# A change to a kernel

A Trainium2 kernel in raw Bass. Each change is traced through the code before it is run; then its result is given, and at the end why.

## The inputs

From the reference program:

~~~python
kernel_name = 'mk_adj_resnorm_d1_adj_r2_b3974e'
_drawn_inputs = setup_inputs
def setup_inputs(seed: int=0):
    np.random.seed(seed)
    _w = jnp.asarray
    def _rec_inputs():
        import jax
        import jax.numpy as jnp
        _gk = jax.random.key(seed)
        x = -0.0002928 + 1 * jax.random.normal(jax.random.fold_in(_gk, 1), (2048, 512), jnp.float32)
        _w = (1.0 + jnp.arange(2048, dtype=jnp.float32)) ** (-0.5)
        _w = _w / _w.mean()
        _pij = jnp.clip(0.00195312 * _w[:, None] * _w[None, :], 0.0, 1.0)
        _a = jax.random.uniform(jax.random.fold_in(_gk, 2), (2048, 2048)) < _pij
        _af = _a.astype(jnp.float32)
        adj = _af
        return (x, adj)
    x, adj = _rec_inputs()
    def _L0_gnn_setup():
        import jax, jax.numpy as jnp
        import numpy as np
        N = 2048
        D_IN = 512
        H = 16
        DH = D_IN // H
        ALPHA = 0.2
        MASK_VAL = -65500.0
        key = jax.random.key(seed)
        ks = jax.random.split(key, 7)
        x = jax.random.normal(ks[0], (N, D_IN), dtype=jnp.float32)
        adj = jax.random.randint(ks[1], (N, N), 0, 2).astype(jnp.float32)
        s = 1.0 / np.sqrt(D_IN)
        W_seq = jax.random.normal(ks[2], (D_IN, D_IN), dtype=jnp.float32) * s
        a1 = jax.random.normal(ks[3], (DH,), dtype=jnp.float32) / np.sqrt(DH)
        a2 = jax.random.normal(ks[4], (DH,), dtype=jnp.float32) / np.sqrt(DH)
        W_out = jax.random.normal(ks[5], (D_IN, D_IN), dtype=jnp.float32) * s
        b_out = jax.random.normal(ks[6], (D_IN,), dtype=jnp.float32) * 0.01
        return {'x': x, 'adj': adj, 'W_seq': W_seq, 'a1': a1, 'a2': a2, 'W_out': W_out, 'b_out': b_out}
    _L0_gnn_all = _L0_gnn_setup()
    _L0_gnn_in = {k: v for k, v in _L0_gnn_all.items() if k in ('W_seq', 'a1', 'a2', 'W_out', 'b_out')}
    del _L0_gnn_all
    return {'x': x, 'adj': adj, 'L0_gnn_W_seq': _L0_gnn_in['W_seq'], 'L0_gnn_a1': _L0_gnn_in['a1'], 'L0_gnn_a2': _L0_gnn_in['a2'], 'L0_gnn_W_out': _L0_gnn_in['W_out'], 'L0_gnn_b_out': _L0_gnn_in['b_out']}
def setup_inputs(seed=0):
    import zlib
    import numpy as np
    out = dict(_drawn_inputs(seed))
    spreads = {}
    factors = {'L0_gnn_b_out': 7.183}
    for name, (base, spread) in spreads.items():
        noise = np.random.default_rng([zlib.crc32(name.encode()), seed]).standard_normal(out[name].shape)
        drawn = base * np.exp(spread * noise) if base else spread * noise
        out[name] = jnp.asarray(drawn.astype(out[name].dtype))
    for name, factor in factors.items():
        out[name] = (out[name] * factor).astype(out[name].dtype)
    return out
~~~

## The kernel

This version passes the check below. Parts that the changes do not touch are left out, as marked.

~~~python
from contextlib import ExitStack
import concourse.bass as bass
from concourse import mybir
F32 = mybir.dt.float32
F16 = mybir.dt.float16
U32 = mybir.dt.uint32
I8 = mybir.dt.int8
F8 = mybir.dt.float8e4
ALU = mybir.AluOpType
ACT = mybir.ActivationFunctionType
AX = mybir.AxisListType
P = 128
N, D, H, DH = 2048, 512, 16, 32
NT = N // P
KT = D // P
SLOPE = 0.2
EPS = 1e-5
HW = DH + 1
VW = 2 * HW
# ... lines 20 to 25 stand in the diff
GRP = 4
GROUPS = H // GRP
ITB = 3
BANKS = -(-NT // ITB)
FULL = NT // ITB * ITB
XS, STAGE = 6, 4
FIVE, SIX, SEVEN = (1, 4, 7, 10, 13), (1, 4, 6, 9, 11, 14), (1, 3, 6, 8, 10, 12, 14)
DVE_TILES = (SIX, SIX, SEVEN, SEVEN, SIX, SIX, SIX, FIVE, SIX, SIX, SIX, FIVE, SIX, SEVEN, SEVEN, SEVEN)
# ... lines 34 to 43 stand in the diff
def round_range(h):
    first = sum(ROUNDS[:h])
    return range(first, first + ROUNDS[h])
# ... lines 47 to 50 left out
def gat_kernel(nc, x, adj, W_seq, a1, a2, W_out, b_out, out):
    with ExitStack() as ctx:
        def sb(name, shape, dt):
            return ctx.enter_context(nc.sbuf_tensor(name, shape, dt))
        def sem(name):
            return ctx.enter_context(nc.semaphore(name))
        adj8 = sb("adj8", [P, NT, N], I8)
        Vp = sb("Vp", [P, H, NT, 2, VW], F16)
        acc = sb("acc", [P, NT, H * HW], F32)
        abc = sb("abc", [P, 2, N], F32)
        tring = sb("tring", [P, RING, N], I8)
        low = sb("low", [P, NT, VW], F32)
        cab = sb("cab", [P, GRP, NT, VW], F32)
        ab = sb("ab", [P, NT, 2 * H], F32)
        Es = sb("Es", [P, NT, 2, H], F32)
        xp = sb("xp", [P, NT, 2, HW], F32)
        vsc = sb("vsc", [P, H], F32)
        seq = acc[:].rearrange("p t (h c) -> p t h c", c=HW)
# ... lines 69 to 75 stand in the diff
        HV = NT * 2 * VW
        stage = flat[:, 0:2 * STAGE * N].bitcast(F32).rearrange("p (r n) -> p r n", r=STAGE)
        Wx = flat[:, 12 * HV:].bitcast(F32)[:, 0:2 * KT * WC].rearrange("p (k s c) -> p k s c", k=KT, s=2)
# ... lines 79 to 86 stand in the diff
        idh = flat[:, 15 * HV:15 * HV + P]
        deg = flat[:, 15 * HV + P:15 * HV + P + 4].bitcast(F32)
        noedge = flat[:, 15 * HV + P + 4:15 * HV + P + 8].bitcast(I8)
        a12_row = misc[0:1, 500:500 + 2 * DH]
        a12 = adj8[:, 0, 0:8 * DH].bitcast(F32)
        wtmp = [acc[:, (2 + r) * KT:(3 + r) * KT, 0:D].rearrange("p k (h d) -> p k h d", h=H) for r in range(2)]
        Wo_sb = abc[:, 0, :].rearrange("p (k n) -> p k n", k=KT)
        free = flat.bitcast(F32)
# ... lines 95 to 97 left out
        HID = 4
# ... lines 99 to 104 left out
        shift = free[:, 16 * D + 20:16 * D + 22]
        idl = free[:, 17 * D:17 * D + P]
        mhalf = free[:, 16 * D + 18:16 * D + 19]
# ... lines 108 to 116 stand in the diff
        adj_loaded = [sem(f"adj_loaded{r}") for r in range(STAGE)]
        ident0, ident, ident_l = sem("ident0"), sem("ident"), sem("ident_l")
        wa_prod, wa_ready = [sem("wa_prod1"), sem("wa_prod2")], sem("wa_ready")
        x_turned, x_copied, seq_made, ab_copied, seq_copied = (
            sem(s) for s in ("x_turned", "x_copied", "seq_made", "ab_copied", "seq_copied"))
# ... lines 122 to 130 stand in the diff
        abc_loaded = [sem("abc_loaded0"), sem("abc_loaded1")]
        above, u_ready, t_ready, t_free = sem("above"), sem("u_ready"), sem("t_ready"), sem("t_free")
        bank0_done, low_copied, joined = sem("bank0_done"), sem("low_copied"), sem("joined")
        adj_done, adj_copied, fin_step = sem("adj_done"), sem("adj_copied"), sem("fin_step")
        wo_loaded, bout_loaded = sem("wo_loaded"), sem("bout_loaded")
        xr_loaded = [sem("xr_loaded0"), sem("xr_loaded1")]
        stored = [sem("stored0"), sem("stored1")]
        den_inv, rden_ready, mhalf_set = sem("den_inv"), sem("rden_ready"), sem("mhalf_set")
        hid_ready, h_turned, h_copied, z_made = (sem(s) for s in ("hid_ready", "h_turned", "h_copied", "z_made"))
        shift_ready, out_last = sem("shift_ready"), sem("out_last")
        z_ready, zneg_ready, e_ready, elu_ready, y_ready = (sem(s) for s in ("z_ready", "zneg_ready", "e_ready", "elu_ready", "y_ready"))
        stats_ready, mv_ready, v_eps, rstd_ready, out_ready = (sem(s) for s in ("stats_ready", "mv_ready", "v_eps", "rstd_ready", "out_ready"))
# ... lines 143 to 148 left out
        def slot(jt):
            return tring[:, jt, :]
        def slot_free(eng, h, jt):
# ... lines 152 to 158 stand in the diff
            if h == 0:
# ... lines 160 to 165 stand in the diff
                if t >= XS:
                    sp.wait_ge(x_turned, t - XS + 1)
                sp.dma_start(xs[:, t % XS, :], x_t(t)).then_inc(x_loaded[t % XS], 16)
            def load_adj(t):
                if t >= STAGE:
                    sp.wait_ge(adj_cast, t - STAGE + 1)
                sp.dma_start(stage[:, t % STAGE, :], adj_n[t // 2, t % 2]).then_inc(adj_loaded[t % STAGE], 16)
# ... lines 173 to 198 stand in the diff
            sp.dma_start(bout, b_out.rearrange("(o d) -> o d", o=1).partition_broadcast(P)).then_inc(bout_loaded, 16)
            for i in range(NT + 2):
                r = i % 2
                if i < NT:
                    if i >= 2:
                        sp.wait_ge(y_ready, i - 1)
                    sp.dma_start(xr[:, r, :], x_t(i)).then_inc(xr_loaded[r], 16)
                if i >= 2:
                    if i <= NT:
                        sp.wait_ge(out_ready, i - 1)
                    else:
                        sp.wait_ge(out_last, 1)
                    sp.dma_start(out_n[(i - 2) // 2, i % 2], ot[:, r, :]).then_inc(stored[r], 16)
            for q in range(2):
                sp.wait_ge(stored[q], 16 * NT // 2)
        @block.tensor
        def _(pe):
            pe.wait_ge(ident, 2)
            def turn_x(t):
                r = t % 2
                pe.wait_ge(x_loaded[t % XS], 16 * (t // XS + 1))
                if t >= 2:
                    pe.wait_ge(x_copied, t - 1)
# ... lines 222 to 239 stand in the diff
                if it >= 2:
                    pe.wait_ge(adj_ready[r], it // 2)
                for q in range(NT // 2):
# ... lines 243 to 293 stand in the diff
                    mm = pe.matmul(bank[b][:, c * 2 * VW:(c + 1) * 2 * VW],
                                   slot(jt)[:, it * P:(it + 1) * P].bitcast(F8), Vp[:, h, jt, :, :],
                                   start=(jt == 0 and c == 0), stop=(jt == NT - 1), skip_group_check=True)
                return mm
# ... lines 298 to 303 stand in the diff
                    for part in range(2):
                        mm = pe.matmul(bank[6 + s % 2][:, 0:GRP * HW], adj8[:, jt, it * P:(it + 1) * P].bitcast(F8),
                                       Vp[:, GRP * g:GRP * (g + 1), jt, part, HW:VW],
                                       start=(jt == 0 and part == 0), stop=(jt == NT - 1 and part == 1))
                mm.then_inc(adj_done, 1)
            for h in range(H):
                pe.wait_ge(v_ready, h + 2 if h > 0 else 1)
# ... lines 311 to 317 stand in the diff
                    if jt == MID_AT:
                        for s in round_range(h)[:MID[h]]:
                            adj_products(s)
                if h == H - 1:
                    for b in range(BANKS):
                        for jt in range(NT - LAST, NT):
                            if b == 0:
                                pe.wait_ge(t_ready, NT * h + jt + 1)
                            mm = mask_products(h, jt, range(b * ITB, min((b + 1) * ITB, NT)))
                        if b == 0:
                            mm.then_inc(bank0_done, 1)
                    mm.then_inc(t_free, LAST)
# ... lines 330 to 334 left out
            for i in range(NT + 1):
                if i < NT:
# ... lines 337 to 339 left out
                    for k in range(KT):
                        mm = pe.transpose(bank[6 + i % 2][:, k * P:(k + 1) * P], hid[:, i % HID, k * P:(k + 1) * P], idl)
                    mm.then_inc(h_turned, 1)
                if i >= 1:
# ... lines 344 to 349 left out
                    for k in range(KT):
                        mm = pe.matmul(bank[q], hT[:, q, k * P:(k + 1) * P], Wo_sb[:, k, :],
                                       start=(k == 0), stop=(k == KT - 1))
# ... lines 353 to 358 stand in the diff
                if t >= 2:
                    act.wait_ge(seq_made, t - 1)
                act.copy(xT[:, r, :], bank[r]).then_inc(x_copied, 1)
            def cast_adj(it):
# ... lines 363 to 366 left out
                act.activation(tring[:, it, :], stage[:, it % STAGE, :], ACT.Copy, bias=BASE, scale=EDGE,
                               accum_out=deg[:, r:r + 1]).then_inc(adj_cast, 1)
            def copy_adj(it):
                act.wait_ge(adj_turned, it + 1)
# ... lines 371 to 406 stand in the diff
            def copy_adj_sums(s):
                it, g = s % NT, s // NT
                act.wait_ge(adj_done, s + 1)
                act.activation(acc[:, it, GRP * HW * g:GRP * HW * (g + 1)], bank[6 + s % 2][:, 0:GRP * HW],
                               ACT.Copy).then_inc(adj_copied, 1)
            def by_bank(tiles):
                return sums[:, tiles.start // ITB:tiles.stop // ITB, 0:ITB * 2 * VW].rearrange("p b (c w) -> p b c w", c=ITB)
            def copy_low(tiles):
                for s in range(2):
                    if tiles.stop <= FULL:
                        into = low[:, tiles, s * HW:(s + 1) * HW].rearrange("p (b c) w -> p b c w", c=ITB)
                        made = by_bank(tiles)[:, :, :, VW + s * HW:VW + (s + 1) * HW]
                    else:
                        into, made = low[:, FULL, s * HW:(s + 1) * HW], bank[BANKS - 1][:, VW + s * HW:VW + (s + 1) * HW]
                    copied = act.activation(into, made, ACT.Copy, scale=1.0 / LO[s])
                return copied
            for h in range(H):
                row_loaded(act, h)
                among, behind = ([], []) if h == 0 else (list(round_range(h - 1)[:MID[h - 1]]), list(round_range(h - 1)[MID[h - 1]:]))
                for jt in range(NT):
                    if jt not in DVE_TILES[h]:
# ... lines 428 to 439 stand in the diff
                        copy_adj_sums(among.pop(0))
                    if h > 0 and jt == SUMS_AT[h]:
                        act.wait_ge(joined, h - 1)
                        act.wait_ge(t_free, NT * h)
                        copy_low(slice(0, FULL))
                        copy_low(slice(FULL, NT)).then_inc(low_copied, 1)
                    if h > 0 and jt >= ADJ_SUMS_AT[h] and behind:
                        copy_adj_sums(behind.pop(0))
                    for k, at in zip(SPLITS[h], HIGH_AT[h]):
                        if jt == at:
                            split_high(k)
            act.wait_ge(joined, H - 1)
            act.wait_ge(bank0_done, 1)
            copy_low(slice(0, ITB)).then_inc(low_copied, 1)
            act.wait_ge(t_free, NT * H)
            copy_low(slice(ITB, FULL))
            copy_low(slice(FULL, NT)).then_inc(low_copied, 1)
            def turn_hidden(i):
# ... lines 458 to 460 left out
                act.copy(hT[:, i % 2, :], bank[6 + i % 2]).then_inc(h_copied, 1)
            turn_hidden(0)
            turn_hidden(1)
            for i in range(NT):
# ... lines 465 to 468 left out
                act.activation(et[:, r, :], zt[:, r, :], ACT.Relu, scale=-1.0).then_inc(zneg_ready, 1)
                act.wait_ge(zneg_ready, i + 1)
                act.activation(et[:, r, :], et[:, r, :], ACT.Exp, scale=-1.0).then_inc(e_ready, 1)
                if i + 2 < NT:
                    turn_hidden(i + 2)
                if i >= 1:
# ... lines 475 to 477 left out
                    act.activation(ot[:, q, :], yt[:, q, :], ACT.Identity, bias=shift[:, q:q + 1],
                                   scale=rstd[:, q:q + 1]).then_inc(out_ready, 1)
        @block.vector
# ... lines 481 to 488 stand in the diff
                                  Wx[:, k, :, 0:half].rearrange("p s (h d) -> p s h d", d=DH),
                                  a12[:, 0:DH].unsqueeze(1).unsqueeze(1).to_broadcast([P, 2, H // 2, DH]), ALU.mult).then_inc(wa_prod[0], 1)
                for r in range(2):
                    dve.wait_ge(wa_prod[r], k + 1)
                    dve.tensor_reduce(Wx[:, k, r, half:WC], wtmp[r][:, k], AX.X, ALU.add).then_inc(wa_ready, 1)
            def fix_adj(it):
                r, rows = it % 2, tring[:, it, :].bitcast(U32)
                dve.wait_ge(adj_cast, it + 1)
                dve.tensor_scalar(noedge[:, 4 * r:4 * r + 4], deg[:, r:r + 1].to_broadcast([P, 4]), N * BASE, EDGE,
                                  ALU.is_equal, ALU.mult).then_inc(noedge_set, 1)
                dve.wait_ge(noedge_set, it + 1)
# ... lines 500 to 566 stand in the diff
            dve.wait_ge(e_scaled, 2)
            dve.wait_ge(scales_set, 1)
            dve.wait_ge(seq_copied, NT)
            def values(k, tiles=slice(0, NT)):
                n = tiles.stop - tiles.start
# ... lines 572 to 578 stand in the diff
                                                   in1=xp[:, tiles, s, :], op0=ALU.mult, op1=ALU.add)
                low.then_inc(v_ready, 1)
            def join(h, tiles):
                into, lo = cab[:, h % GRP, tiles, :], low[:, tiles, :]
                if tiles.stop <= FULL:
                    high = sums[:, tiles.start // ITB:tiles.stop // ITB, 0:ITB * 2 * VW].rearrange("p b (c w) -> p b c w", c=ITB)[:, :, :, 0:VW]
                    into, lo = (t.rearrange("p (b c) w -> p b c w", c=ITB) for t in (into, lo))
                else:
                    high, into, lo = bank[BANKS - 1][:, 0:VW], cab[:, h % GRP, FULL, :], low[:, FULL, :]
                return dve.tensor_tensor(into, lo, high, ALU.add)
            def finish(step, first, n, done, tiles=slice(0, NT)):
                nt, k = tiles.stop - tiles.start, first % GRP
                part = [cab[:, k:k + n, tiles, s * HW:(s + 1) * HW].rearrange("p h t c -> p t h c") for s in range(2)]
                acc_h, R = seq[:, tiles, first:first + n, :], ab[:, tiles, first:first + n]
# ... lines 593 to 595 left out
                if step == 1:
                    dve.wait_ge(r_out, 1)
                    dve.wait_ge(fin_step, 3 * done + 1)
                    dve.tensor_tensor(acc_h, acc_h, R.unsqueeze(3).to_broadcast([P, nt, n, HW]), ALU.mult).then_inc(fin_step, 1)
# ... lines 600 to 613 stand in the diff
                    if h == 0 and jt == 0:
                        for s in range(2):
                            dve.wait_ge(adj_ready[s], NT // 2)
                    if jt in DVE_TILES[h]:
                        dve.wait_ge(above, dve_count(h, jt))
                    else:
                        dve.wait_ge(u_ready, act_count(h, jt))
# ... lines 621 to 632 stand in the diff
                    if h > 0 and jt == SUMS_AT[h]:
                        dve.wait_ge(low_copied, h)
                        if h > GRP:
                            dve.wait_ge(fin_step, 3 * (h - GRP))
                        join(h - 1, slice(0, FULL))
                        join(h - 1, slice(FULL, NT)).then_inc(joined, 1)
                    for k, at in zip(SPLITS[h], LOW_AT[h]):
                        if jt == at:
                            split_low(k)
                    for k, at in zip(SPLITS[h], VALUES_AT[h]):
                        if jt == at:
                            dve.wait_ge(v_ready, k + 1)
                            values(k)
                    if h >= GRP and jt in FINISH_AT:
                        finish(FINISH_AT.index(jt), h - GRP, 1, h - GRP)
            def hidden(i):
                if i >= HID:
                    dve.wait_ge(h_turned, i - HID + 1)
                dve.tensor_tensor(hid[:, i % HID, :].rearrange("p (h d) -> p h d", h=H), seq[:, i, :, 0:DH],
                                  rden[:, i, :].unsqueeze(2).to_broadcast([P, H, DH]), ALU.mult).then_inc(hid_ready, 1)
            for part, tiles in enumerate((slice(0, ITB), slice(ITB, NT))):
                done = H - GRP + 2 * part
                dve.wait_ge(joined, H - 1)
                for step in range(3):
                    finish(step, H - GRP, GRP - 1, done, tiles)
                dve.wait_ge(low_copied, H + part)
                if part == 0:
                    join(H - 1, tiles).then_inc(joined, 1)
                else:
                    join(H - 1, slice(ITB, FULL))
                    join(H - 1, slice(FULL, NT)).then_inc(joined, 1)
# ... lines 664 to 667 left out
                dve.reciprocal(rden[:, tiles], seq[:, tiles, :, DH]).then_inc(den_inv, 1)
                dve.wait_ge(den_inv, 1 + part)
                dve.tensor_tensor(rden[:, tiles], rden[:, tiles], vsc[:].unsqueeze(1).to_broadcast([P, tiles.stop - tiles.start, H]),
                                  ALU.mult).then_inc(rden_ready, 1)
# ... lines 672 to 684 left out
            for i in range(NT):
                r = i % 2
                dve.wait_ge(z_made, i + 1)
                dve.tensor_tensor(zt[:, r, :], bank[r], bout, ALU.add).then_inc(z_ready, 1)
# ... lines 689 to 695 left out
                dve.scalar_tensor_tensor(out=yt[:, r, :], in0=zt[:, r, :], scalar=0.0, in1=et[:, r, :],
                                         op0=ALU.max, op1=ALU.add).then_inc(elu_ready, 1)
                dve.wait_ge(elu_ready, i + 1)
                dve.wait_ge(xr_loaded[r], 16 * (i // 2 + 1))
                dve.scalar_tensor_tensor(out=yt[:, r, :], in0=yt[:, r, :], scalar=-1.0, in1=xr[:, r, :],
                                         op0=ALU.add, op1=ALU.add).then_inc(y_ready, 1)
# ... lines 702 to 705 left out
            dve.tensor_scalar(ot[:, r, :], yt[:, r, :], mv[:, r, 0:1], rstd[:, r:r + 1],
                              ALU.subtract, ALU.mult).then_inc(out_last, 1)
        @block.gpsimd
        def _(pool):
            pool.memset(idf, 0.0).then_inc(ident0, 1)
            pool.memset(idh, 0.0).then_inc(ident0, 1)
            pool.wait_ge(ident0, 2)
# ... lines 713 to 725 stand in the diff
            pool.wait_ge(t_free, NT * (H - 2))
            pool.memset(idl, 0.0).then_inc(ident_l, 1)
# ... lines 728 to 731 left out
            def inverse_deviation(i):
# ... lines 733 to 736 left out
                pool.tensor_scalar(rstd[:, r:r + 1], mv[:, r, 1:2], EPS, None, ALU.add).then_inc(v_eps, 1)
                pool.wait_ge(v_eps, i + 1)
                pool.tensor_tensor(rstd[:, r:r + 1], rstd[:, r:r + 1], mhalf, ALU.pow).then_inc(rstd_ready, 1)
                if i < NT - 1:
                    pool.wait_ge(rstd_ready, i + 1)
                    pool.tensor_scalar(shift[:, r:r + 1], mv[:, r, 0:1], rstd[:, r:r + 1], -1.0, ALU.mult, ALU.mult).then_inc(shift_ready, 1)
# ... lines 743 to 746 left out
def kernel(**inputs):
# ... lines 748 to 753 left out
    for name in _INS:
        a = _np.ascontiguousarray(inputs[name])
        arrays[f"in_{name}_dram"] = a
        args.append(nc.dram_tensor(f"in_{name}_dram", a.shape, _mybir.dt.from_np(a.dtype), kind="ExternalInput").ap())
    args.append(nc.dram_tensor("out_0_dram", (N, D), F32, kind="ExternalOutput").ap())
# ... lines 759 to 761 left out
~~~

## The check

Each version is built for the chip and then run in the instruction-level simulator with its race detector on. The run must end, and the outputs must be finite and agree with the reference within bounds. A version can fail by a data race, a semaphore race, a deadlock, NaN or inf, wrong values, a read of memory that it has not written, or a refusal by the build. The simulator fills memory that was never written with NaN and refuses most reads of bytes that still belong to an earlier tile.

## Change 1, to the kernel above

~~~diff
--- before.py
+++ after.py
@@ -20,6 +20,7 @@
 LO = (2.0 ** 11, 1.0)
 TOP = 2.0 ** 13
 TINY = 2.0 ** -100
+EXPONENT = 0x7F800000
 EDGE = 56.0
 BASE = 64.0
 RING = NT
@@ -34,10 +35,12 @@
 MID, MID_AT = (0,) + (2,) * (H - 1), 7
 ROUNDS = (4, 4, 4, 4, 4, 4, 4, 4, 4, 4, 4, 4, 5, 5, 6, 0)
 SPLITS = ((1, 2, 3), (4,), (5,), (6,), (7,), (8,), (9,), (10,), (11,), (12,), (13,), (14,), (15,), (), (), ())
+PARTS = (slice(0, 4), slice(4, NT))
+SOON = 3 * N // 4
 SUMS_AT = (None, 1) + (4,) * (H - 2)
-VALUES_AT = ((0, 5, 10),) + ((1,),) * (H - 1)
-HIGH_AT = ((3, 8, 13),) + ((6,),) * (H - 1)
-LOW_AT = ((5, 10, 14),) + ((9,),) * (H - 1)
+VALUES_AT = ((3, 7, 11),) + ((1,),) * (H - 1)
+HIGH_AT = ((5, 9, 13),) + ((6,),) * (H - 1)
+LOW_AT = ((6, 10, 14),) + ((9,),) * (H - 1)
 ADJ_SUMS_AT = (None, 2) + (6,) * (H - 2)
 FINISH_AT = (11, 12, 13)
 LAST = 6
@@ -69,7 +72,7 @@
         rows = abc[:].rearrange("p r n -> p (r n)")
         xs = rows[:, 0:XS * D].rearrange("p (r n) -> p r n", r=XS)
         xT = rows[:, XS * D:(XS + 2) * D].rearrange("p (r n) -> p r n", r=2)
-        aT = abc[0:H, 1, :]
+        aT = abc[:, 1, 0:2 * P]
         half = D // 2
         WC = half + H
         flat = Vp[:].rearrange("p h t s c -> p (h t s c)")
@@ -79,8 +82,8 @@
         early = flat[:, 14 * HV + 256:15 * HV].bitcast(F32)
         nbs = early[:, 0:NT * H].rearrange("p (t h) -> p t h", t=NT)
         misc = early[:, NT * H:]
-        ones, mx, diag, mcol = misc[:, 0:P], misc[:, 128:160], misc[:, 160:192], misc[:, 192:193]
-        Mb, vinv = misc[:, 196:196 + 2 * H], misc[:, 228:228 + H]
+        ones, mx, most, mcol = misc[:, 0:P], misc[:, 128:160], misc[:, 160:192], misc[:, 192:193]
+        Mb, vinv = misc[:, 196:196 + H], misc[:, 228:228 + H]
         idf = misc[:, 372:372 + P]
         E = tring[:, NT - 1, :].bitcast(F32).rearrange("p (t s h) -> p t s h", t=NT, s=2)
         mxc = misc[:, 244:244 + 8 * H].rearrange("p (c k) -> p c k", c=4)
@@ -108,9 +111,9 @@
         sums = ctx.enter_context(nc.psum_tensor("sums", [P, BANKS, 512], F32))
         bank = [sums[:, k, :] for k in range(BANKS)]
         bank += [ctx.enter_context(nc.psum_tensor(f"bank{k}", [P, 512], F32))[:] for k in range(BANKS, 8)]
-        turned_a = (bank[0], bank[0], bank[1], bank[4])
-        spread_a = (bank[2], bank[0], bank[1], bank[4])
-        scratch = nc.dram_tensor("a_rows", [H, N], F32, kind="Internal")
+        row0_bank = (bank[0], bank[0], bank[1], bank[0])
+        Mps = bank[6][:, 2 * P:2 * P + 2 * H]
+        scratch = nc.dram_tensor("a_rows", [NT * H, P], F32, kind="Internal")
         w_loaded, a12_loaded = [sem(f"w_loaded{k}") for k in range(KT)], sem("a12_loaded")
         a12_spread, a12_copied = sem("a12_spread"), sem("a12_copied")
         x_loaded = [sem(f"x_loaded{r}") for r in range(XS)]
@@ -122,9 +125,9 @@
         adj_cast, noedge_set, adj_fixed, adj_turned = (sem(s) for s in ("adj_cast", "noedge_set", "adj_fixed", "adj_turned"))
         adj_ready = [sem("adj_ready0"), sem("adj_ready1")]
         a_turned, a_copied, row0_spread, row0_copied = (sem(s) for s in ("a_turned", "a_copied", "row0_spread", "row0_copied"))
-        a_stored = [sem(f"a_stored{c}") for c in range(4)]
-        ones_set, mx_part, mx_ready, mx_turned, mcol_ready, diag_ready, mx_spread, Mb_ready = (
-            sem(s) for s in ("ones_set", "mx_part", "mx_ready", "mx_turned", "mcol_ready", "diag_ready", "mx_spread", "Mb_ready"))
+        a_stored, most_ready = sem("a_stored"), sem("most_ready")
+        ones_set, mx_part, mx_ready, mx_turned, mcol_ready, mx_spread, Mb_ready = (
+            sem(s) for s in ("ones_set", "mx_part", "mx_ready", "mx_turned", "mcol_ready", "mx_spread", "Mb_ready"))
         e_in, e_out, r_sum, r_in, r_out = (sem(s) for s in ("e_in", "e_out", "r_sum", "r_in", "r_out"))
         vsc_step, scales_set, e_scaled = sem("vsc_step"), sem("scales_set"), sem("e_scaled")
         xp_made, high_made, v_ready = sem("xp_made"), sem("high_made"), sem("v_ready")
@@ -152,7 +155,9 @@
             if h > 0:
                 eng.wait_ge(t_free, NT * (h - 1) + jt + 1)
             else:
-                eng.wait_ge(adj_turned, NT)
+                eng.wait_ge(adj_turned, jt + 1)
+        def projected(t, columns):
+            return sums[:, 2 + t % 2:5 + t % 2:2, columns]
         def row(h):
             return abc[:, h % 2, :]
         def row_loaded(eng, h):
@@ -160,6 +165,8 @@
                 eng.wait_ge(row0_copied, 4)
             else:
                 eng.wait_ge(abc_loaded[h % 2], 16 * ((h + 1) // 2))
+        def load_w(eng, k):
+            eng.dma_start(Wx[:, k, :, 0:half], W_seq[k * P:(k + 1) * P, :].rearrange("p (s c) -> p s c", s=2)).then_inc(w_loaded[k], 16)
         @block.sync
         def _(sp):
             def load_x(t):
@@ -173,26 +180,24 @@
             load_x(0)
             for r, a in enumerate((a1, a2)):
                 sp.dma_start(a12_row[:, r * DH:(r + 1) * DH], a.rearrange("(o d) -> o d", o=1)).then_inc(a12_loaded, 16)
-            for k in range(KT):
-                sp.dma_start(Wx[:, k, :, 0:half], W_seq[k * P:(k + 1) * P, :].rearrange("p (s c) -> p s c", s=2)).then_inc(w_loaded[k], 16)
+            for k in range(1, KT, 2):
+                load_w(sp, k)
             for t in range(1, XS - 2):
                 load_x(t)
             for t in range(NT):
                 load_adj(t)
                 if t + XS - 2 < NT:
                     load_x(t + XS - 2)
-            for c in range(4):
-                sp.wait_ge(a_copied, c + 1)
-                sp.dma_start(scratch[:, c * 512:(c + 1) * 512], aT[:, c * 512:(c + 1) * 512]).then_inc(a_stored[c], 16)
-            for c in range(4):
-                sp.wait_ge(a_stored[c], 16)
-            sp.wait_ge(row0_spread, 4)
+            sp.wait_ge(a_copied, 1)
+            sp.dma_start(scratch.rearrange("(g p) n -> p g n", p=P), aT.rearrange("p (g n) -> p g n", n=P)).then_inc(a_stored, 16)
+            sp.wait_ge(a_stored, 16)
             for h in range(1, H):
                 if h == 1:
                     sp.wait_ge(seq_made, NT)
                 if h >= 2:
                     sp.wait_ge(t_ready, NT * (h - 1))
-                sp.dma_start(row(h), scratch[h:h + 1, :].partition_broadcast(P)).then_inc(abc_loaded[h % 2], 16)
+                sp.dma_start(row(h).rearrange("p (t n) -> p t n", n=P),
+                             scratch.rearrange("(t h) n -> h t n", h=H)[h].partition_broadcast(P)).then_inc(abc_loaded[h % 2], 16)
             sp.wait_ge(t_ready, NT * (H - 1))
             sp.dma_start(Wo_sb, W_out.rearrange("(k p) n -> p k n", p=P)).then_inc(wo_loaded, 16)
             sp.wait_ge(t_free, NT * (H - 2))
@@ -222,18 +227,20 @@
                 for k in range(KT):
                     mm = pe.transpose(bank[r][:, k * P:(k + 1) * P], xs[:, t % XS, k * P:(k + 1) * P], idf)
                 mm.then_inc(x_turned, 1)
-            def project(t):
+            def project(t, columns=slice(0, WC)):
                 r = t % 2
                 pe.wait_ge(x_copied, t + 1)
                 if t >= 2:
                     pe.wait_ge(seq_copied, t - 1)
                 for k in range(KT):
-                    if t == 0:
+                    if t == 0 and columns.start == 0:
+                        pe.wait_ge(w_loaded[k], 16)
+                    if t == 1:
                         pe.wait_ge(wa_ready, 2 * k + 2)
                     for s in range(2):
-                        mm = pe.matmul(bank[2 + 2 * s + r][:, 0:WC], xT[:, r, k * P:(k + 1) * P], Wx[:, k, s, :],
-                                       start=(k == 0), stop=(k == KT - 1))
-                mm.then_inc(seq_made, 1)
+                        mm = pe.matmul(bank[2 + 2 * s + r][:, columns], xT[:, r, k * P:(k + 1) * P], Wx[:, k, s, columns],
+                                       start=(k == 0 and columns.start == 0), stop=(k == KT - 1), skip_group_check=(t == 0))
+                return mm
             def turn_adj(it):
                 r = it % 2
                 pe.wait_ge(adj_fixed, it + 1)
@@ -243,51 +250,57 @@
                     mm = pe.transpose(bank[6 + r].bitcast(F16)[:, q * P:(q + 1) * P],
                                       tring[:, it, 2 * q * P:2 * (q + 1) * P].bitcast(F16), idh)
                 mm.then_inc(adj_turned, 1)
-            def turn_a(tiles):
+            def spread_row0(c, tiles):
                 for t in tiles:
-                    mm = pe.transpose(turned_a[t // 4][0:H, t % 4 * P:(t % 4 + 1) * P], ab[:, t, 0:H], idf)
+                    mm = pe.transpose(row0_bank[c][:, t % 4 * P:(t % 4 + 1) * P], ab[:, t, 0:1].to_broadcast([P, P]), idf)
                     if t % 4 == 3:
-                        mm.then_inc(a_turned, 1)
+                        mm.then_inc(row0_spread, 1)
             pe.wait_ge(ones_set, 1)
             pe.wait_ge(a12_loaded, 32)
             pe.matmul(bank[5][:, 0:2 * DH], ones[0:1, :], a12_row, start=True, stop=True).then_inc(a12_spread, 1)
             turn_x(0)
-            for t in range(NT - 2):
+            project(0, slice(0, half))
+            turn_x(1)
+            turn_x(2)
+            project(1)
+            project(0, slice(half, WC)).then_inc(seq_made, 2)
+            turn_adj(0)
+            turn_x(3)
+            project(2).then_inc(seq_made, 1)
+            turn_adj(1)
+            turn_adj(2)
+            for t in range(3, NT - 2):
                 turn_x(t + 1)
-                project(t)
+                project(t).then_inc(seq_made, 1)
                 turn_adj(t)
             turn_x(NT - 1)
             pe.wait_ge(x_copied, NT - 1)
-            turn_a(range(0, 4))
-            project(NT - 2)
+            pe.wait_ge(ab_copied, 12)
+            spread_row0(0, range(0, 4))
+            project(NT - 2).then_inc(seq_made, 1)
             turn_adj(NT - 2)
             turn_adj(NT - 1)
-            pe.wait_ge(a_copied, 1)
-            turn_a(range(4, 8))
+            pe.wait_ge(row0_copied, 1)
+            spread_row0(1, range(4, 8))
             pe.wait_ge(x_copied, NT)
-            turn_a(range(8, 12))
-            project(NT - 1)
-            def spread_row0(c):
-                pe.wait_ge(a_copied, c + 1)
-                pe.matmul(spread_a[c], ones[0:1, :], aT[0:1, c * 512:(c + 1) * 512], start=True, stop=True).then_inc(row0_spread, 1)
-            pe.wait_ge(seq_copied, NT - 1)
-            spread_row0(0)
-            turn_a(range(12, 15))
+            spread_row0(2, range(8, 12))
+            project(NT - 1).then_inc(seq_made, 1)
+            pe.wait_ge(row0_copied, 2)
+            pe.wait_ge(ab_copied, NT - 1)
+            spread_row0(3, range(12, 15))
             pe.wait_ge(ab_copied, NT)
-            turn_a(range(15, NT))
-            spread_row0(1)
+            spread_row0(3, range(15, NT))
             pe.wait_ge(mx_ready, 1)
             pe.wait_ge(adj_ready[0], NT // 2)
             pe.transpose(bank[6][0:2 * H, 0:P], mx, idf).then_inc(mx_turned, 1)
-            spread_row0(2)
-            pe.wait_ge(diag_ready, 1)
-            pe.matmul(bank[6][:, 0:2 * H], ones[0:2 * H, :], diag[0:2 * H, :], start=True, stop=True).then_inc(mx_spread, 1)
-            spread_row0(3)
+            pe.wait_ge(mcol_ready, 1)
+            pe.matmul(Mps, mcol[0:2 * H, :].to_broadcast([2 * H, P]), idf[0:2 * H, 0:2 * H], start=True, stop=True).then_inc(mx_spread, 1)
+            pe.wait_ge(adj_ready[1], NT // 2)
+            for g in range(2):
+                mm = pe.transpose(bank[7][:, g * P:(g + 1) * P], ab[:, 8 * g:8 * (g + 1), 0:H], idf)
+            mm.then_inc(a_turned, 1)
             pe.wait_ge(row0_copied, 4)
             pe.wait_ge(seq_copied, NT)
-            pe.wait_ge(Mb_ready, 1)
-            for s in range(2):
-                pe.wait_ge(adj_ready[s], NT // 2)
             def mask_products(h, jt, tiles):
                 for it in tiles:
                     b, c = it // ITB, it % ITB
@@ -298,6 +311,10 @@
             def adj_products(s):
                 it, g = s % NT, s // NT
                 pe.wait_ge(v_ready, GRP * (g + 1) + 1)
+                if s == 0:
+                    pe.wait_ge(Mb_ready, 1)
+                if s == 1:
+                    pe.wait_ge(a_copied, 1)
                 if s >= 2:
                     pe.wait_ge(adj_copied, s - 1)
                 for jt in range(NT):
@@ -311,7 +328,7 @@
                 if h > 0:
                     pe.wait_ge(joined, h)
                 for jt in range(NT if h < H - 1 else NT - LAST):
-                    if h == 0 and jt == NT // 2:
+                    if h == 0 and jt == PARTS[1].start:
                         pe.wait_ge(v_ready, 2)
                     pe.wait_ge(t_ready, NT * h + jt + 1)
                     mask_products(h, jt, range(NT)).then_inc(t_free, 1)
@@ -353,6 +370,8 @@
                     mm.then_inc(z_made, 1)
         @block.scalar
         def _(act):
+            for k in range(0, KT, 2):
+                load_w(act, k)
             def copy_x(t):
                 r = t % 2
                 act.wait_ge(x_turned, t + 1)
@@ -371,36 +390,36 @@
                 turned = bank[7].bitcast(I8).rearrange("p (q i s) -> p q s i", q=NT // 2, s=2)
                 act.activation(adj8[:].rearrange("p (q s) n -> p q s n", s=2)[:, :, :, it * P:(it + 1) * P],
                                turned, ACT.Copy, bias=-BASE).then_inc(adj_ready[1], 1)
-            def copy_a(c):
-                act.wait_ge(a_turned, c + 1)
-                act.copy(aT[:, c * 512:(c + 1) * 512], turned_a[c][0:H, :]).then_inc(a_copied, 1)
             def copy_row0(c):
                 act.wait_ge(row0_spread, c + 1)
-                act.copy(row(0)[:, c * 512:(c + 1) * 512], spread_a[c]).then_inc(row0_copied, 1)
+                act.copy(row(0)[:, c * 512:(c + 1) * 512], row0_bank[c]).then_inc(row0_copied, 1)
             copy_x(0)
             cast_adj(0)
             for t in range(NT - 1):
                 copy_x(t + 1)
                 if t == NT - 2:
-                    copy_a(0)
+                    copy_row0(0)
                 cast_adj(t + 1)
                 if t % 2 == 0 and t > 0:
                     copy_adj(t - 1)
-            copy_a(1)
-            copy_a(2)
-            copy_adj(NT - 1)
-            copy_row0(0)
-            copy_a(3)
             copy_row0(1)
             copy_row0(2)
+            copy_adj(NT - 1)
+            def sign(h, jt, columns=slice(0, N)):
+                return act.activation(slot(jt)[:, columns], row(h)[:, columns], ACT.Sign, bias=ab[:, jt, H + h:H + h + 1], scale=-1.0)
+            act.wait_ge(row0_copied, 3)
+            act.wait_ge(ab_copied, 1)
+            slot_free(act, 0, 0)
+            sign(0, 0, slice(0, SOON))
             copy_row0(3)
-            for n, heads in enumerate((slice(0, 1), slice(1, H))):
+            def factors(n, heads):
                 act.wait_ge(e_in, n + 1)
                 act.activation(E[:, :, 1, heads], E[:, :, 0, heads], ACT.Exp, scale=-SLOPE).then_inc(e_out, 1)
                 act.wait_ge(e_out, 2 * n + 1)
                 act.activation(E[:, :, 0, heads], E[:, :, 0, heads], ACT.Exp, scale=-1.0).then_inc(e_out, 1)
+            factors(0, slice(0, 1))
             def split_high(k, tiles=slice(0, NT)):
-                act.wait_ge(xp_made, k + 2 if k > 0 else tiles.stop // (NT // 2))
+                act.wait_ge(xp_made, k + 2 if k > 0 else 1 + PARTS.index(tiles))
                 for s in range(2):
                     high = act.activation(Vp[:, k, tiles, 0, s * HW:(s + 1) * HW], xp[:, tiles, s, :], ACT.Copy, scale=1.0 / LO[s])
                 high.then_inc(high_made, 1)
@@ -428,12 +447,15 @@
                         slot_free(act, h, jt)
                         if h == 0 and jt == NT - 1:
                             act.wait_ge(e_scaled, 4)
-                        act.activation(slot(jt), row(h), ACT.Sign, bias=ab[:, jt, H + h:H + h + 1],
-                                       scale=-1.0).then_inc(u_ready, 1)
+                        sign(h, jt, slice(SOON, N) if h == 0 and jt == 0 else slice(0, N)).then_inc(u_ready, 1)
                     if h == 0 and jt == 0:
-                        split_high(0, slice(0, NT // 2))
-                        split_high(0, slice(NT // 2, NT))
-                    if h == 0 and jt == 3:
+                        split_high(0, PARTS[0])
+                    if h == 0 and jt == 2:
+                        split_high(0, PARTS[1])
+                        factors(1, slice(1, H))
+                        act.wait_ge(a_turned, 1)
+                        act.copy(aT, bank[7][:, 0:2 * P]).then_inc(a_copied, 1)
+                    if h == 0 and jt == 5:
                         act.wait_ge(r_in, 1)
                         act.activation(ab[:, :, 0:H], ab[:, :, 0:H], ACT.Exp, scale=SLOPE - 1.0).then_inc(r_out, 1)
                     if h > 0 and jt < ADJ_SUMS_AT[h] and among:
@@ -481,8 +503,9 @@
         def _(dve):
             dve.memset(ones, 1.0).then_inc(ones_set, 1)
             dve.wait_ge(a12_spread, 1)
-            dve.tensor_copy(a12, bank[5][:, 0:2 * DH]).then_inc(a12_copied, 1)
-            dve.wait_ge(a12_copied, 1)
+            dve.tensor_copy(a12[:, 0:DH], bank[5][:, 0:DH]).then_inc(a12_copied, 1)
+            dve.tensor_scalar(a12[:, DH:2 * DH], bank[5][:, DH:2 * DH], -1.0, None, ALU.mult).then_inc(a12_copied, 1)
+            dve.wait_ge(a12_copied, 2)
             for k in range(KT):
                 dve.wait_ge(w_loaded[k], 16)
                 dve.tensor_tensor(wtmp[0][:, k].rearrange("p (s h) d -> p s h d", s=2),
@@ -500,67 +523,69 @@
                 dve.tensor_tensor(rows, rows, noedge[:, 4 * r:4 * r + 4].bitcast(U32).to_broadcast([P, N // 4]),
                                   ALU.bitwise_or).then_inc(adj_fixed, 1)
             def copy_ab(t):
-                r = t % 2
                 dve.wait_ge(seq_made, t + 1)
-                dve.tensor_copy(ab[:, t, 0:H], bank[2 + r][:, half:WC])
-                dve.tensor_scalar(ab[:, t, H:2 * H], bank[4 + r][:, half:WC], -1.0, None, ALU.mult).then_inc(ab_copied, 1)
-                for s in range(2):
-                    dve.tensor_reduce(nbs[:, t, s * H // 2:(s + 1) * H // 2],
-                                      bank[2 + 2 * s + r][:, 0:half].rearrange("p (h d) -> p h d", d=DH), AX.X, ALU.max,
-                                      apply_absolute_value=True).then_inc(mx_part, 1)
+                dve.tensor_copy(ab[:, t, :].rearrange("p (s h) -> p s h", s=2), projected(t, slice(half, WC))).then_inc(ab_copied, 1)
+                dve.tensor_reduce(nbs[:, t, :].rearrange("p (s h) -> p s h", s=2),
+                                  projected(t, slice(0, half)).rearrange("p s (h d) -> p s h d", d=DH), AX.X, ALU.max,
+                                  apply_absolute_value=True).then_inc(mx_part, 1)
             def copy_seq(t):
-                for s in range(2):
-                    copied = dve.tensor_copy(seq[:, t, s * H // 2:(s + 1) * H // 2, 0:DH],
-                                             bank[2 + 2 * s + t % 2][:, 0:half].rearrange("p (h d) -> p h d", d=DH))
-                copied.then_inc(seq_copied, 1)
-            def largest(c):
-                dve.wait_ge(ab_copied, 4 * c + 4)
-                dve.wait_ge(mx_part, 8 * c + 8 + 2 * c)
-                dve.tensor_reduce(mxc[:, c, 0:H], ab[:, 4 * c:4 * c + 4, H:2 * H].rearrange("p t h -> p h t"), AX.X, ALU.min,
+                dve.tensor_copy(seq[:, t, :, 0:DH].rearrange("p (s h) d -> p s h d", s=2),
+                                projected(t, slice(0, half)).rearrange("p s (h d) -> p s h d", d=DH)).then_inc(seq_copied, 1)
+            def largest(c, tiles):
+                dve.wait_ge(ab_copied, tiles.stop)
+                dve.wait_ge(mx_part, tiles.stop + 2 * c)
+                dve.tensor_reduce(mxc[:, c, 0:H], ab[:, tiles, H:2 * H].rearrange("p t h -> p h t"), AX.X, ALU.min,
                                   negate=True).then_inc(mx_part, 1)
-                dve.tensor_reduce(mxc[:, c, H:2 * H], nbs[:, 4 * c:4 * c + 4].rearrange("p t h -> p h t"), AX.X,
+                dve.tensor_reduce(mxc[:, c, H:2 * H], nbs[:, tiles].rearrange("p t h -> p h t"), AX.X,
                                   ALU.max).then_inc(mx_part, 1)
             def copy_adj(it):
                 dve.wait_ge(adj_turned, it + 1)
                 turned = bank[6].bitcast(I8).rearrange("p (q i s) -> p q s i", q=NT // 2, s=2)
                 dve.tensor_scalar(adj8[:].rearrange("p (q s) n -> p q s n", s=2)[:, :, :, it * P:(it + 1) * P],
                                   turned, -BASE, None, ALU.add).then_inc(adj_ready[0], 1)
+            def above_row(h, jt, columns=slice(0, N)):
+                return dve.tensor_scalar(slot(jt)[:, columns], row(h)[:, columns], ab[:, jt, H + h:H + h + 1], -1.0, ALU.is_gt, ALU.mult)
             fix_adj(0)
             for t in range(NT):
                 if t + 1 < NT:
                     fix_adj(t + 1)
                 if t % 2 == 1:
                     copy_adj(t - 1)
+                if t == NT - 1:
+                    dve.wait_ge(row0_copied, 3)
+                    slot_free(dve, 0, 1)
+                    above_row(0, 1, slice(0, SOON))
                 copy_ab(t)
                 if t < NT - 1:
                     copy_seq(t)
-                if t % 4 == 3:
-                    largest(t // 4)
-            dve.wait_ge(mx_part, 10 * (NT // 4))
-            dve.tensor_reduce(mx, mxc.rearrange("p c k -> p k c"), AX.X, ALU.max).then_inc(mx_ready, 1)
+                if t % 4 == 3 and t < NT - 1:
+                    largest(t // 4, slice(t - 3, t + 1))
+                if t == NT - 2:
+                    largest(3, slice(t - 2, t + 1))
+                    dve.wait_ge(mx_part, NT - 1 + 8)
+                    dve.tensor_reduce(most, mxc.rearrange("p c k -> p k c"), AX.X, ALU.max).then_inc(most_ready, 1)
+            dve.wait_ge(most_ready, 1)
+            dve.wait_ge(ab_copied, NT)
+            dve.scalar_tensor_tensor(out=mx[:, 0:H], in0=ab[:, NT - 1, H:2 * H], scalar=-1.0, in1=most[:, 0:H],
+                                     op0=ALU.mult, op1=ALU.max)
+            dve.wait_ge(mx_part, NT + 8)
+            dve.tensor_tensor(mx[:, H:2 * H], nbs[:, NT - 1, :], most[:, H:2 * H], ALU.max).then_inc(mx_ready, 1)
             copy_seq(NT - 1)
             dve.wait_ge(mx_turned, 1)
             dve.tensor_reduce(mcol[0:2 * H, :], bank[6][0:2 * H, 0:P], AX.X, ALU.max).then_inc(mcol_ready, 1)
-            dve.wait_ge(mcol_ready, 1)
-            dve.tensor_scalar(diag[0:2 * H, :], idf[0:2 * H, 0:2 * H], mcol[0:2 * H, :], None, ALU.mult).then_inc(diag_ready, 1)
             dve.wait_ge(mx_spread, 1)
-            dve.tensor_copy(Mb, bank[6][:, 0:2 * H]).then_inc(Mb_ready, 1)
-            dve.wait_ge(Mb_ready, 1)
-            Mrow = Mb[:, 0:H].unsqueeze(1).to_broadcast([P, NT, H])
-            for heads in (slice(0, 1), slice(1, H)):
-                dve.tensor_tensor(E[:, :, 0, heads], ab[:, :, H:2 * H][:, :, heads], Mrow[:, :, heads], ALU.add).then_inc(e_in, 1)
-            dve.tensor_scalar(vsc[:], Mb[:, H:2 * H], TINY, None, ALU.max).then_inc(vsc_step, 1)
+            dve.tensor_tensor(E[:, :, 0, 0:1], ab[:, :, H:H + 1], Mps[:, 0:1].unsqueeze(1).to_broadcast([P, NT, 1]), ALU.add).then_inc(e_in, 1)
+            dve.tensor_scalar(vsc[:], Mps[:, H:2 * H], TINY, None, ALU.max).then_inc(vsc_step, 1)
             dve.wait_ge(vsc_step, 1)
-            dve.tensor_scalar(vsc[:].bitcast(U32), vsc[:].bitcast(U32), 0x7F800000, None, ALU.bitwise_and).then_inc(vsc_step, 1)
-            dve.wait_ge(vsc_step, 2)
-            dve.reciprocal(vinv, vsc[:]).then_inc(vsc_step, 1)
+            dve.tensor_scalar(vinv.bitcast(U32), vsc[:].bitcast(U32), EXPONENT, EXPONENT, ALU.bitwise_and, ALU.bitwise_xor).then_inc(vsc_step, 1)
+            dve.tensor_scalar(vsc[:].bitcast(U32), vsc[:].bitcast(U32), EXPONENT, None, ALU.bitwise_and).then_inc(vsc_step, 1)
+            dve.tensor_copy(Mb, Mps[:, 0:H]).then_inc(Mb_ready, 1)
+            Mrow = Mb.unsqueeze(1).to_broadcast([P, NT, H])
             dve.wait_ge(vsc_step, 3)
-            dve.tensor_scalar(vinv, vinv, TOP, None, ALU.mult).then_inc(vsc_step, 1)
-            dve.wait_ge(vsc_step, 4)
             def scale_factors(n, heads):
                 dve.wait_ge(e_out, 2 * n + 2)
                 for s in range(2):
-                    dve.scalar_tensor_tensor(out=Es[:, :, s, heads], in0=E[:, :, s, heads], scalar=LO[s],
+                    dve.scalar_tensor_tensor(out=Es[:, :, s, heads], in0=E[:, :, s, heads], scalar=LO[s] * TOP / 2,
                                              in1=vinv[:, heads].unsqueeze(1).to_broadcast([P, NT, heads.stop - heads.start]),
                                              op0=ALU.mult, op1=ALU.mult).then_inc(e_scaled, 1)
             scale_factors(0, slice(0, 1))
@@ -572,7 +597,7 @@
                 dve.tensor_tensor(xp[:, tiles], seq[:, tiles, k, :].unsqueeze(2).to_broadcast([P, n, 2, HW]),
                                   Es[:, tiles, :, k:k + 1].to_broadcast([P, n, 2, HW]), ALU.mult).then_inc(xp_made, 1)
             def split_low(k, tiles=slice(0, NT)):
-                dve.wait_ge(high_made, k + 2 if k > 0 else tiles.stop // (NT // 2))
+                dve.wait_ge(high_made, k + 2 if k > 0 else 1 + PARTS.index(tiles))
                 for s in range(2):
                     low = dve.scalar_tensor_tensor(out=Vp[:, k, tiles, 1, s * HW:(s + 1) * HW],
                                                    in0=Vp[:, k, tiles, 0, s * HW:(s + 1) * HW], scalar=-LO[s],
@@ -600,14 +625,12 @@
                 if step == 2:
                     dve.wait_ge(fin_step, 3 * done + 2)
                     dve.tensor_tensor(acc_h, acc_h, part[0], ALU.add).then_inc(fin_step, 1)
-            for q in range(2):
-                values(0, slice(q * NT // 2, (q + 1) * NT // 2))
+            values(0, PARTS[0])
             for h in range(H):
                 row_loaded(dve, h)
                 def compare(jt):
                     slot_free(dve, h, jt)
-                    dve.tensor_scalar(slot(jt), row(h), ab[:, jt, H + h:H + h + 1], -1.0,
-                                      ALU.is_gt, ALU.mult).then_inc(above, 1)
+                    above_row(h, jt, slice(SOON, N) if h == 0 and jt == 1 else slice(0, N)).then_inc(above, 1)
                 for jt in range(NT):
                     if jt + 1 in DVE_TILES[h]:
                         compare(jt + 1)
@@ -621,12 +644,18 @@
                     words = slot(jt).bitcast(U32)
                     dve.tensor_tensor(words, adj8[:, jt, :].bitcast(U32), words, ALU.bitwise_and).then_inc(t_ready, 1)
                     if h == 0 and jt == 0:
-                        split_low(0, slice(0, NT // 2))
-                        split_low(0, slice(NT // 2, NT))
+                        split_low(0, PARTS[0])
+                    if h == 0 and jt == 1:
+                        values(0, PARTS[1])
+                        dve.wait_ge(Mb_ready, 1)
+                        dve.tensor_tensor(E[:, :, 0, 1:H], ab[:, :, H + 1:2 * H], Mrow[:, :, 1:H], ALU.add).then_inc(e_in, 1)
+                    if h == 0 and jt == 2:
+                        split_low(0, PARTS[1])
                         scale_factors(1, slice(1, H))
                         dve.wait_ge(e_scaled, 4)
                         dve.wait_ge(scales_set, 2)
-                        dve.wait_ge(a_turned, 4)
+                    if h == 0 and jt == 3:
+                        dve.wait_ge(a_turned, 1)
                         dve.tensor_tensor(ab[:, :, 0:H], ab[:, :, 0:H], Mrow, ALU.add).then_inc(r_sum, 1)
                         dve.wait_ge(r_sum, 1)
                         dve.tensor_scalar(ab[:, :, 0:H], ab[:, :, 0:H], 0.0, None, ALU.max).then_inc(r_in, 1)
@@ -713,13 +742,13 @@
             for t in (idf, idh):
                 pool.affine_select(out=t, in_=t, compare_op=ALU.not_equal, fill=1.0, base=0,
                                    pattern=[[-1, P]], channel_multiplier=1).then_inc(ident, 1)
-            pool.wait_ge(a12_copied, 1)
+            pool.wait_ge(a12_copied, 2)
             for k in range(KT):
                 pool.wait_ge(w_loaded[k], 16)
                 pool.tensor_tensor(wtmp[1][:, k].rearrange("p (s h) d -> p s h d", s=2),
                                    Wx[:, k, :, 0:half].rearrange("p s (h d) -> p s h d", d=DH),
                                    a12[:, DH:2 * DH].unsqueeze(1).unsqueeze(1).to_broadcast([P, 2, H // 2, DH]), ALU.mult).then_inc(wa_prod[1], 1)
-            pool.wait_ge(vsc_step, 2)
+            pool.wait_ge(vsc_step, 3)
             pool.wait_ge(seq_copied, NT)
             for heads in (slice(0, 1), slice(1, H)):
                 pool.tensor_copy(seq[:, :, heads, DH], vsc[:, heads].unsqueeze(1).to_broadcast([P, NT, heads.stop - heads.start])).then_inc(scales_set, 1)
~~~

### Trace

1. The diff in order.
- Constants: EXPONENT, PARTS (0:4, 4:16), SOON=1536; head 0's VALUES/HIGH/LOW schedules change.
- aT becomes `abc[:, 1, 0:2 * P]`; `diag` becomes `most`; Mb shrinks to H columns.
- PSUM: row0_bank = banks 0,0,1,0; Mps is bank 6, columns 256:288. DRAM scratch becomes [256,128].
- Semaphores: a_stored is single, most_ready is new, diag_ready is gone.
- slot_free for h=0 waits `adj_turned, jt + 1`. New helpers: `projected`, `load_w`.
- SP: W loads k=1,3; one aT store; permuted row loads. ACT loads k=0,2.
- PE: project(0) is split in columns; row 0 is spread by broadcast transposes; the mx spread and turn_a are rebuilt; waits move into adj_products.
- ACT and DVE: early partial sign/compare, factors, wide copies, split maximum, bitwise inverse, moved head-0 work. Pool: waits for a12_copied 2 and vsc_step 3.

2. Split project(0). The first call writes columns 0:256 of banks 2 and 4, with start at k=0. That clears the written bits of each whole bank. The second call writes 256:272 with start false: does it add stale data? Those columns have not been written since the clear, so k=0 overwrites and k=1..3 accumulate, which is the flag rule of the Trainium skill's PSUM page. In between, project(1) touches only banks 3 and 5, and turn_x uses 0 and 1. The attention columns of Wx are ready because project(1), earlier on PE, waited `wa_ready, 2 * k + 2` up to 8. The first call reads 0:half while DVE writes half:WC, so the bytes are disjoint. Bank 5's a12 was copied before any wa_ready.

3. Can xT[0] be overwritten before the second call? copy_x(2) waits `seq_made, 1`, and seq_made first rises, by 2, after that call. project(2) makes it 3. turn_x(2) needs x_copied 1 and turn_x(3) needs 2. turn_adj(2) needs adj_fixed 3 and adj_ready[0] 1; DVE gives both at t=1, with seq_made already 2 and ACT's cast_adj(2) following copy_x(2). No cycle. Middle trip t=7: project waits x_copied 8 and seq_copied 6, as before.

4. `projected(t)` is sums[2:5:2] or sums[3:6:2], so banks 2,4 or 3,5 of six. PE's next tile uses the other pair. The copies are [P,2,16] and [P,2,8,32] on both sides; the reduce gives [P,2,8]. The negated a12 half feeds Wx[:, k, 1, half:], so the ab sign is kept. Pool and DVE wait for both a12 copies.

5. Row 0. Transposing ab[:, t, 0:1] broadcast to [P,P] gives a[j] on every output partition. Spread 0 goes to bank 0 after x_copied 15. Spread 1 reuses bank 0 after row0_copied 1, spread 2 takes bank 1 after x_copied 16, and spread 3 takes bank 0 after row0_copied 2. Tiles 0 to 11 are covered by ab_copied 12, the others by 15 and 16. row0_spread reaches 4. The copies land on xs slots 0 to 3, after ACT's copy_x(15) waited x_turned 16; their last tiles 12 to 15 have been read.

6. Tail cycle? PE's turn_adj(15) needs cast 15, which on ACT follows copy_row0(0); that needs only spread 0, issued before it. DVE at t=15 waits row0_copied 3, which needs spreads 1 and 2 and no action of DVE at t=15. Spread 3 then needs ab_copied 16, which DVE reaches after its early compare. ACT's early sign waits only its own 3, ab_copied 1 and adj_turned 1. This closes without a loop.

7. Early writes to slots 0 and 1 follow the turns of tiles 0 and 1. They cover 0:1536 of row 0; the rest follows row0_copied 4. u_ready and above still tick once per tile, on the later half of an in-order engine. E occupies slot 15: DVE writes it after mx_spread, which follows turn_adj(15) in PE's program order. ACT's sign at jt=15 waits e_scaled 4.

8. Maximum. At t=3, 7, 11 the mx_part thresholds are 4, 10, 16. At t=14 there are 15 copies plus 6, meeting 21; then 23 gates `most`. After t=15 it is 24, matching NT+8. `most` gets its own semaphore. -ab is max'ed with most, so the last tile's sign is right. The layout holds: most 160:192, mcol 192, Mb 196:212, vinv 228:244, mxc 244:372, idf from 372.

9. mcol broadcast times the 32×32 identity gives mcol[n] everywhere. Bank 6's first read ends at mcol_ready before Mps is written. DVE instructions take one PSUM input each. Inverse: (bits & EXPONENT) ^ EXPONENT turns exponent e into 255-e, a value 2/2^(e-127); `LO[s] * TOP / 2` cancels the 2. e is at least 27 through TINY. vsc_step ends at 3, for DVE and Pool alike.

10. Are the lost Mb_ready waits needed before the mask products? Those use banks 0 to 5; row0_copied 4 and seq_copied 16 guard them. Bank 6 is guarded at s=0 by Mb_ready, bank 7 at s=1 by a_copied. Both adj_ready waits remain on PE before adj8 is used.

11. Head 0. values P0 makes xp_made 1; ACT's high at jt 0 and DVE's low make v_ready 1, and PE stops at jt=4 for 2. DVE jt=1 gives xp_made 2 and e_in 2; ACT jt=2 then makes high_made 2 and e_out 4; DVE jt=2 consumes both. values(1) at jt 3 needs v_ready 2. High and low for heads 1 to 3 at 5/6, 9/10, 13/14 need xp_made and high_made k+2. ACT jt=5 waits r_in from DVE jt=3, which waits a_turned before altering ab[0:H]; PE issues that turn before the mask products. No cycle.

12. Row scratch. The transpose of ab[:, 8g:8g+8, 0:H] puts (t',h) on partition 16t'+h. The store puts it at DRAM row 128g+16t'+h = 16t+h, and the load picks rows t*16+h as [16,128]. aT overlays xs slot 4, whose last tile is 10. The row(1) load waits a_stored 16 and seq_made 16, so the removed row0_spread wait has no reader left to protect.

13. Legality. The stationary operand with two free dims, the zero-step one, `scratch.rearrange` on a handle and `partition_broadcast` of a [16,128] pattern are new forms. Partitions stay in dim 0. The Trainium skill does not say how the builder treats them; no printed line contradicts them.

14. The forecast is a pass. The riskiest new access is the late-column project(0) over xT[0] and the cleared bits, closed by `project(0, slice(half, WC)).then_inc(seq_made, 2)` and the earlier start. The remaining doubt is a builder refusal of a new operand form.

Verdict before the run: it passes the check (chance of passing: 80 in 100).

### Result

The version was refused by the build.

~~~text
AssertionError: matmul: the stationary operand (lhsT) lowers to [[512, 128], [32, 8], [1, 16]], which must be a [K, M] pattern with exactly one free dimension (got 3 dims including the partition dim); slice or rearrange lhsT so its free dims merge (the compiler back end: "RHS AP can only have one free dimension")
  line 788, in kernel: gat_kernel(nc, *args)
  line 219, in gat_kernel: @block.tensor
  line 300, in _: mm = pe.transpose(bank[7][:, g * P:(g + 1) * P], ab[:, 8 * g:8 * (g + 1), 0:H], idf)
~~~

## Trying a fix

The message refuses `pe.transpose` on `ab[:, 8 * g:8 * (g + 1), 0:H]`. The transposed operand is the stationary one. A row of `ab` is 16·32 = 512 elements and a tile is 32 wide, so taking 16 of 32 columns from eight tiles leaves free dims [32, 8] and [1, 16], which cannot merge. Change 1 added this line; step 13 listed the form only as new. A repair can take one contiguous run of 128 columns. Four whole tiles, both halves, are such a run: 4·32 = 128. Four transposes then fill bank 7, and `aT`, the scratch, the row load and the copy must take 32 rows per tile. This needs no staging copy or semaphore. The broadcast stationaries have one free dim.

~~~diff
--- before.py
+++ after.py
@@ -73,5 +73,5 @@
         xs = rows[:, 0:XS * D].rearrange("p (r n) -> p r n", r=XS)
         xT = rows[:, XS * D:(XS + 2) * D].rearrange("p (r n) -> p r n", r=2)
-        aT = abc[:, 1, 0:2 * P]
+        aT = abc[:, 1, 0:4 * P]
         half = D // 2
         WC = half + H
@@ -114,5 +114,5 @@
         row0_bank = (bank[0], bank[0], bank[1], bank[0])
         Mps = bank[6][:, 2 * P:2 * P + 2 * H]
-        scratch = nc.dram_tensor("a_rows", [NT * H, P], F32, kind="Internal")
+        scratch = nc.dram_tensor("a_rows", [NT * 2 * H, P], F32, kind="Internal")
         w_loaded, a12_loaded = [sem(f"w_loaded{k}") for k in range(KT)], sem("a12_loaded")
         a12_spread, a12_copied = sem("a12_spread"), sem("a12_copied")
@@ -198,5 +198,5 @@
                     sp.wait_ge(t_ready, NT * (h - 1))
                 sp.dma_start(row(h).rearrange("p (t n) -> p t n", n=P),
-                             scratch.rearrange("(t h) n -> h t n", h=H)[h].partition_broadcast(P)).then_inc(abc_loaded[h % 2], 16)
+                             scratch.rearrange("(t h) n -> h t n", h=2 * H)[h].partition_broadcast(P)).then_inc(abc_loaded[h % 2], 16)
             sp.wait_ge(t_ready, NT * (H - 1))
             sp.dma_start(Wo_sb, W_out.rearrange("(k p) n -> p k n", p=P)).then_inc(wo_loaded, 16)
@@ -297,6 +297,6 @@
             pe.matmul(Mps, mcol[0:2 * H, :].to_broadcast([2 * H, P]), idf[0:2 * H, 0:2 * H], start=True, stop=True).then_inc(mx_spread, 1)
             pe.wait_ge(adj_ready[1], NT // 2)
-            for g in range(2):
-                mm = pe.transpose(bank[7][:, g * P:(g + 1) * P], ab[:, 8 * g:8 * (g + 1), 0:H], idf)
+            for g in range(4):
+                mm = pe.transpose(bank[7][:, g * P:(g + 1) * P], ab[:].rearrange("p t c -> p (t c)")[:, g * P:(g + 1) * P], idf)
             mm.then_inc(a_turned, 1)
             pe.wait_ge(row0_copied, 4)
@@ -455,5 +455,5 @@
                         factors(1, slice(1, H))
                         act.wait_ge(a_turned, 1)
-                        act.copy(aT, bank[7][:, 0:2 * P]).then_inc(a_copied, 1)
+                        act.copy(aT, bank[7][:, 0:4 * P]).then_inc(a_copied, 1)
                     if h == 0 and jt == 5:
                         act.wait_ge(r_in, 1)
~~~

Each transpose now reads one run of 128 columns. Row 32t + h of the scratch holds head h of tile t, which the load picks; the negated halves are stored but never loaded. `aT` covers exactly 512 columns, xs slot 4, whose last tile is 10, and bank 7 holds 512 values, guarded as before. The remaining risk is another refusal in the scalar, vector or Pool blocks, such as the stepped slice of `sums`, or a race hidden so far. Chance of passing: 77 in 100.

The patched version passed the check.

The patched version passed, which bears out the operand's pattern as the cause. It was not run on a chip. The patch cures the fault and adds no order or semaphore. It gives up part of the change's compactness: the transposes, the copy and the store carry twice as many rows, half of them never loaded. The contiguous run of 128 columns was this repair's choice: the rule asks only for one free dimension. One tile per transpose with a layout of `aT` to match, or a packed copy of the a half before the turn, would also meet it; neither was run.

## Why change 1 failed

Without a DoubleRow `perf_mode`, the builder allows a stationary operand exactly one free dimension once its dimensions have merged, and in a transpose the data is that operand. The rule comes from the message, which quotes the compiler back end. Two free dimensions of more than one element each merge only where the outer step equals the inner step times the inner count; here that would be 16 against a step of 32, and the negated half lies between the tiles' runs. The replaced `turn_a` transposed `ab[:, t, 0:H]`, one tile at a time, and so kept to it.

On a chip. The build refuses this version, so no program exists and nothing reaches a chip.

The trace in hindsight. Step 13 met the place and let it go: "The stationary operand with two free dims", then "no printed line contradicts them". It never wrote down the lowered pattern, though `ab = sb("ab", [P, NT, 2 * H], F32)` is enough to derive it. Every other transpose or matmul printed gives its stationary operand one free dimension, which made this one the outlier to weigh. Step 12 used the same slice to check the layout `16t'+h` and took the operand's legality for granted.

Step 13 also put the zero-step stationary operand and the `scratch.rearrange` and `partition_broadcast` forms under the same doubt. The patched version keeps such forms, so they are not the fault. Step 14 kept "a builder refusal of a new operand form" only as a remainder and forecast a pass. It named the late-column `project(0)` the riskiest new access, yet the patched version keeps that access and passes.

To carry over. When a change widens a transpose or a stationary matmul operand over several tiles, write out its lowered steps and counts: without a DoubleRow `perf_mode` the builder wants exactly one free dimension, so a contiguous slice of more than one column but less than the full width, taken across several tiles, is then refused, while whole contiguous tiles merge.
